# A change to a kernel

A Trainium2 kernel in raw Bass. Each change is traced through the code before it is run; then its result is given, and at the end why.

## The inputs

From the reference program:

~~~python
kernel_name = 'mk_audio_tower_d1_tok_audfeat1024_r4_4cb25a'
~~~

The reference program's inputs, by name, type and shape:

~~~text
x: float32 [32, 375, 256]
L0_tok_Wv: float32 [256, 256]
L0_tok_bv: float32 [256]
L0_tok_Wo: float32 [256, 256]
L0_tok_bo: float32 [256]
L0_tok_decay_w: float32 [32]
L0_attn_wq: float32 [256, 256]
L0_attn_bq: float32 [256]
L0_attn_wk: float32 [256, 256]
L0_attn_bk: float32 [256]
L0_attn_wv: float32 [256, 256]
L0_attn_bv: float32 [256]
L0_attn_wo: float32 [256, 256]
L0_attn_bo: float32 [256]
L0_ffn_router_w: float32 [256, 16]
L0_ffn_wg_r: float32 [16, 256, 64]
L0_ffn_wu_r: float32 [16, 256, 64]
L0_ffn_wd_r: float32 [16, 64, 256]
L0_ffn_wg_s: float32 [2, 256, 128]
L0_ffn_wu_s: float32 [2, 256, 128]
L0_ffn_wd_s: float32 [2, 128, 256]
~~~

## The kernel

This version passes the check below. Parts that the changes do not touch are left out, as marked.

~~~python
from contextlib import ExitStack
import concourse.bass as bass
from concourse import mybir
F32 = mybir.dt.float32
F32R = mybir.dt.float32r
BF16 = mybir.dt.bfloat16
I32 = mybir.dt.int32
U32 = mybir.dt.uint32
ALU = mybir.AluOpType
ACT = mybir.ActivationFunctionType
AX = mybir.AxisListType
P = 128
# ... lines 13 to 15 left out
class Shapes:
    def __init__(self, x, decay_w, wg_r, wg_s):
        self.B, self.S_in, self.D = x.shape
        self.TAPS = decay_w.shape[0]
        self.S = self.S_in + 1
# ... lines 21 to 28 left out
        self.NS = wg_s.shape[0]
# ... lines 30 to 35 left out
        assert self.E * self.MR == 8 * P and self.NS == 2 and wg_s.shape[2] == P
# ... lines 37 to 39 left out
class SharedWeights:
    def __init__(self, sh, sb, sem, router_w, wg_s, wu_s, wd_s):
        self.sh = sh
        self.gate = sb("shared_gate", [P, 2, sh.NS, P])
        self.up = sb("shared_up", [P, 2, sh.NS, P])
        self.down = sb("shared_down", [P, sh.NS, sh.D])
        self.router = sb("w_router", [P, 2, sh.E])
        self.loaded = sem("shared_weights_loaded")
        self.LOADS = 16 * 6
        self.router_w, self.wg_s, self.wu_s, self.wd_s = router_w, wg_s, wu_s, wd_s
    def load(self, eng):
        for k in range(2):
            for dst, src in ((self.gate, self.wg_s), (self.up, self.wu_s)):
                eng.dma_start(dst[:, k, :, :], src.rearrange("n (k p) m -> k p n m", k=2)[k])\
                    .then_inc(self.loaded, 16)
        eng.dma_start(self.down[:, :, :], self.wd_s.rearrange("n m d -> m n d")).then_inc(self.loaded, 16)
        eng.dma_start(self.router[:, :, :], self.router_w.rearrange("(k p) e -> p k e", k=2)).then_inc(self.loaded, 16)
def attention_phase(nc, sem, sh, front, experts, h2_dram, x_sorted, y_sorted, pages_cleared,
                    x, tok_Wv, tok_bv, tok_Wo, tok_bo, decay_w, wq, bq, wk, bk, wv, bv, wo, bo):
    S, D, NT, T, B = sh.S, sh.D, sh.NT, sh.T, sh.B
    BAND = P + sh.TAPS
    GROUPS, UNITS = 4, 7
# ... lines 62 to 65 left out
    with ExitStack() as ctx:
        def sb(name, shape, dt=F32):
            return ctx.enter_context(nc.sbuf_tensor(name, shape, dt))
        bank = [ctx.enter_context(nc.psum_tensor(f"bank{i}", [P, BANK], F32)) for i in range(8)]
# ... lines 70 to 80 left out
        w_mix = [sb(f"w_mix_{s}", [P, 2, D], F32R) for s in ("hi", "lo")]
        w_q = [sb(f"w_q_{s}", [P, 2, D], F32R) for s in ("hi", "lo")]
        w_k = [sb(f"w_k_{s}", [P, 2, D], F32R) for s in ("hi", "lo")]
        w_v = [sb(f"w_v_{s}", [P, 2, D], F32R) for s in ("hi", "lo")]
# ... lines 85 to 91 left out
        q_flat, k_flat, mixed, *nT = front
# ... lines 93 to 102 left out
        q_rows = [sb(f"q_rows{p}", [P, 8, S], F32R) for p in range(2)]
        k_rows = [sb(f"k_rows{p}", [P, 8, S], F32R) for p in range(2)]
        val = [sb(f"val{p}", [P, NT, 8, 64]) for p in range(2)]
        neg_max = sb("neg_max", [P, NT, 2, 8])
        maxT = [sb(f"maxT_{s}", [8, 2, S], F32R) for s in ("hi", "lo")]
# ... lines 108 to 117 left out
        rows_cleared = sem("rows_cleared")
        val_cleared = sem("val_cleared")
        rows_loaded = [[sem(f"rows_loaded{p}_{h}") for h in range(2)] for p in range(2)]
        max_loaded = [[sem(f"max_loaded{p}_{h}") for h in range(2)] for p in range(2)]
# ... lines 122 to 147 left out
        raw = {n: flat0[:, 512 * i:512 * (i + 1)].rearrange("p (k d) -> p k d", k=2)
               for i, n in enumerate(("wq", "wk", "wv", "tv", "to"))}
        perm = {n: flat1[:, 512 * i:512 * (i + 1)].rearrange("p (k d) -> p k d", k=2)
                for i, n in enumerate(("wq", "wk"))}
# ... lines 152 to 159 left out
        bias_row = {n: resid[0][0:1, i, :] for i, n in enumerate(("wq", "wk"))}
        bias_perm = {n: out_rows[0][0:1, i, :] for i, n in enumerate(("wq", "wk"))}
# ... lines 162 to 167 left out
        with nc.Block() as block:
# ... lines 169 to 185 left out
            def _(eng):
# ... lines 187 to 214 left out
            def _(eng):
# ... lines 216 to 222 left out
                for c in range(2):
                    rows = slice(64 * c, 64 * c + 64)
                    eng.wait_ge(idents, 1 + 4 * c)
                    for h in range(2):
                        eng.affine_select(out=own_row[rows, h, :], in_=own_row[rows, h, :],
                                          compare_op=ALU.not_equal, fill=1.0, base=64 * h, pattern=[[-1, P]],
                                          channel_multiplier=1).then_inc(idents, 1)
                        eng.affine_select(out=causal[rows, h, :, :], in_=causal[rows, h, :, :],
                                          compare_op=ALU.is_ge, fill=MASKED, base=64 * h,
                                          pattern=[[0, 4], [-1, P]], channel_multiplier=1).then_inc(idents, 1)
                eng.wait_ge(idents, 9)
# ... lines 234 to 244 stand in the diff
                eng.wait_ge(mix_loaded, MIX_LOADS)
                for i in range(2):
                    for j in range(2):
                        last = eng.transpose(bank[j][:, i * P:(i + 1) * P],
                                             raw["to"][:, i, j * P:(j + 1) * P], ident[:, :])
                last.then_inc(toT_ps, 1)
                eng.wait_ge(toT_sb, 1)
                for j in range(2):
# ... lines 253 to 260 left out
                for i, n in enumerate(("wq", "wk")):
# ... lines 262 to 266 left out
            def _(eng):
# ... lines 268 to 286 left out
                for j in range(2):
                    link(eng.tensor_copy(w_mix[0][:, j, :], bank[2 + j][:, 0:D]))
                    link(eng.tensor_tensor(w_mix[1][:, j, :], bank[2 + j][:, 0:D], w_mix[0][:, j, :].bitcast(F32),
                                           ALU.subtract))
                link(eng.tensor_tensor(bias_mix[:, :], bank[4][:, 0:D], bo_b, ALU.add))
                eng.wait_ge(qkv_loaded, QKV_LOADS)
                for n, scale in (("wq", sh.HD ** -0.5), ("wk", 1.0)):
                    for e in range(2):
                        for h in range(2):
                            for k in range(2):
                                dst = perm[n][:, k, 128 * e + 64 * h:128 * e + 64 * h + 64]
                                src = raw[n][:, k, 128 * h:128 * h + 128].rearrange("p (j e f) -> p j e f", j=4, e=2)
                                eng.tensor_scalar(dst.rearrange("p (f j) -> p j f", j=4), src[:, :, e, :],
                                                  scale, None, ALU.mult)
                            dst = bias_perm[n][:, 128 * e + 64 * h:128 * e + 64 * h + 64]
                            src = bias_row[n][:, 128 * h:128 * h + 128].rearrange("p (j e f) -> p j e f", j=4, e=2)
                            last = eng.tensor_scalar(dst.rearrange("p (f j) -> p j f", j=4), src[:, :, e, :],
# ... lines 304 to 306 left out
                for full, (hi, lo) in ((perm["wq"], w_q), (perm["wk"], w_k), (raw["wv"], w_v)):
                    link(eng.tensor_copy(hi[:, :, :], full))
                    link(eng.tensor_tensor(lo[:, :, :], full, hi[:, :, :].bitcast(F32), ALU.subtract))
# ... lines 310 to 318 left out
        class Step:
            def __init__(self, b, i, first_dense):
# ... lines 321 to 328 left out
                self.dense = {n: first_dense + k for k, n in enumerate(names)}
# ... lines 330 to 336 left out
            def at(self, stage_shift, per, c):
                return (self.b + stage_shift) * per + c + self.i * (2 * per)
# ... lines 339 to 367 left out
        LAST_UNIT = GROUPS * UNITS - 1
# ... lines 369 to 373 left out
        with nc.Block() as block:
            @block.tensor
            def _(eng):
# ... lines 377 to 383 left out
                def split_product(out, pairs):
                    terms = [(a[i], m[j]) for a, m in pairs for i, j in ((0, 0), (0, 1), (1, 0))]
                    for n, (a, m) in enumerate(terms):
                        last = eng.matmul(out, a, m, start=(n == 0), stop=(n == len(terms) - 1),
                                          skip_group_check=True)
                    return last
                def split_rows(bank_, out, pairs, first):
                    terms = [(a[i], m[j]) for a, m in pairs for i, j in ((0, 0), (0, 1), (1, 0))]
                    for n, (a, m) in enumerate(terms):
                        last = eng.matmul(out, a, m, start=(first and n == 0), stop=(n == len(terms) - 1),
# ... lines 394 to 407 left out
                def by_token(st, name, tiles, lhs, rhs):
                    ps = open_bank(st, name)
                    for n, t in enumerate(tiles):
# ... lines 411 to 419 left out
                def normed_T(st, j):
                    ps = open_bank(st, f"nT{j}")
# ... lines 422 to 427 left out
                def query_key(st, name, j, w):
# ... lines 429 to 432 left out
                    src = nT[st.b % 2]
                    close(split_product(ps[:, 0:S], [([w[0][:, k, j * P:(j + 1) * P], w[1][:, k, j * P:(j + 1) * P]],
                                                      [src[0][:, k, :], src[1][:, k, :]]) for k in range(2)]))
                def values(st, n):
                    by_token(st, f"val{n}", [(0, 1), (2,)][n], nT[(st.b + 1) % 2], w_v)
                def out_rows_(st, n):
# ... lines 439 to 441 left out
                    for m, t in enumerate([(0, 1), (2,)][n]):
# ... lines 443 to 447 left out
                def max_T(st, half, shift):
                    ps = open_bank(st, f"maxT{half}")
                    eng.wait_ge(max_taken, st.at(shift, GROUPS * UNITS, 2 * UNITS * (half + 1)))
# ... lines 451 to 454 left out
                def open_max(st, g, u):
# ... lines 456 to 458 left out
                    if not (st.b + 1 == 0 and isinstance(st.i, int) and n < 3):
                        eng.wait_ge(max_taken, st.at(1, GROUPS * UNITS, n + 1 - units_since_same_bank(n)))
                def scores_for_max(st, g, u, m):
                    ps = max_bank(g * UNITS + u)
                    t, heads = MAX_UNITS[u]
                    q, k = q_rows[(st.b + 1) % 2], k_rows[(st.b + 1) % 2]
                    w = KEYS_OF[t]
                    rows, slot = slice(64 * (g % 2), 64 * (g % 2) + 64), 4 * (g // 2) + heads[m]
                    last = eng.matmul(ps[0:T[t], m * w:(m + 1) * w], q[rows, slot, t * P:t * P + T[t]],
                                      k[rows, slot, 0:w], start=False, stop=(m == len(heads) - 1),
# ... lines 469 to 471 left out
                def hide_later_keys(g, u):
# ... lines 473 to 475 left out
                    rows = slice(64 * (g % 2), 64 * (g % 2) + 64)
                    for h in range(2):
                        part, first = min(64, d - 64 * h), 64 * h
                        dst = ps[0:d, 0:m * w].rearrange("q (m w) -> q m w", w=w)[:, :, t * P + first:t * P + d]
                        group = slice(rows.start, rows.start + part)
                        eng.matmul(dst, own_row[group, h, 0:d], causal[group, h, 0:m, first:d],
                                   start=(h == 0), stop=False, skip_group_check=True)
                def open_exp(st, g, u):
# ... lines 484 to 486 left out
                    if not (st.b == 0 and isinstance(st.i, int) and n < 2):
                        eng.wait_ge(exp_done, st.at(0, GROUPS * UNITS, n - 1))
                def scores_for_exp(st, g, u, m):
                    ps = bank_exp[(g * UNITS + u) % 2]
                    t, heads = EXP_UNITS[u]
                    q, k = q_rows[st.b % 2], k_rows[st.b % 2]
# ... lines 493 to 511 left out
                def products_with_values(st, g, shift, t):
# ... lines 513 to 518 left out
                    if t == 0:
                        eng.wait_ge(probs_masked, st.at(shift, GROUPS * NT, g * NT + NT))
                    kk = T[t]
                    for j in range(4):
                        last = eng.matmul(bank_pv[32 * j:32 * j + 32, t * P:S],
                                          val[par][0:kk, t, 4 * (g // 2) + j, 32 * e:32 * e + 32],
# ... lines 525 to 529 left out
                def step(st):
                    for n in range(GROUPS * UNITS):
# ... lines 532 to 561 left out
            def _(eng):
                def take_hi(st, name, dst, rows=P, bias=None):
                    par, k = st.product(name)
                    eng.wait_ge(dense_done, k + 1)
                    src = bank_dense[par][0:rows, 0:S]
                    if bias is None:
                        ins = eng.activation(dst, src, ACT.Copy)
                    else:
                        ins = eng.activation(dst, src, ACT.Identity, bias=bias)
# ... lines 571 to 577 left out
                def keep(st, g, shift):
# ... lines 579 to 581 left out
                    eng.wait_ge(pv_done, st.at(shift, GROUPS, g + 1))
                    eng.activation(sum_of[e][:, :], bank_pv[:, 0:S], ACT.Copy, scale=strip_half[:, 1 - e:2 - e])
                    eng.activation(attn_of[e][:, :], bank_pv[:, 0:S], ACT.Copy, scale=strip_half[:, e:e + 1])\
                        .then_inc(odd_kept if e else even_kept, 1)
                def exps(st, g, u):
                    n = g * UNITS + u
                    if u == 0 and not (isinstance(st.i, int) and st.b == 0 and g < 2):
                        eng.wait_ge(pv_done, st.at(0, GROUPS, g - 1))
                    eng.wait_ge(exp_scores, st.at(0, GROUPS * UNITS, n + 1))
# ... lines 591 to 596 left out
                def clear_pages(st, rows):
                    cleared = rows.rearrange("r d -> (r d)").rearrange("(b p a c) -> b p a c", b=B, p=P, a=2)
# ... lines 599 to 601 left out
                def step(st):
                    for n in range(GROUPS * UNITS):
# ... lines 604 to 616 left out
                        if st.front and n in (8, 9):
                            take_hi(st, f"nT{n - 8}", nT[st.b % 2][0][:, n - 8, :])
# ... lines 619 to 636 left out
            def _(eng):
                HALF_1_AT, HALF_0_AT = (10, 11, 12, 13, 16), (22, 24, 25, 26, 27)
                HI = ["maxT1", "nT0", "nT1", "q0", "q1", "k0", "k1", "maxT0", "conv0", "conv1"]
                def take_lo(st, name, dst, hi, rows=P, bias=None):
                    par, k = st.product(name)
                    eng.wait_ge(dense_hi, st.hi_at + [m for m in HI if m in st.dense].index(name) + 1)
                    src = bank_dense[par][0:rows, 0:S]
                    if bias is None:
                        ins = eng.tensor_tensor(dst, src, hi.bitcast(F32), ALU.subtract)
                    else:
                        ins = eng.scalar_tensor_tensor(out=dst, in0=src, scalar=bias, in1=hi.bitcast(F32),
                                                       op0=ALU.add, op1=ALU.subtract)
                    ins.then_inc(dense_read, 1)
                def maxima(st, g, u):
                    n = g * UNITS + u
                    eng.wait_ge(max_scores, st.at(1, GROUPS * UNITS, n + 1))
# ... lines 653 to 655 left out
                    src = max_bank(n)[0:T[t], 0:len(heads) * w].rearrange("q (m w) -> q m w", w=w)
                    first = 4 * e + heads[0]
                    dst = neg_max[0:T[t], t, hf, first:first + len(heads)]
                    eng.tensor_reduce(dst, src, AX.X, ALU.max, negate=True).then_inc(max_taken, 1)
                def hid_out(st, n):
# ... lines 661 to 664 left out
                    for m, t in enumerate([(0, 1), (2,)][n]):
# ... lines 666 to 668 left out
                def norm_stats(st):
                    _, k = st.product("hid1")
# ... lines 671 to 676 left out
                def values(st, n):
                    par, k = st.product(f"val{n}")
                    if n == 0 and isinstance(st.i, int) and st.b == -1:
                        eng.wait_ge(val_cleared, 2)
                    eng.wait_ge(dense_done, k + 1)
                    for m, t in enumerate([(0, 1), (2,)][n]):
                        dst = val[(st.b + 1) % 2][0:T[t], t, :, :].rearrange("k a (q f) -> k a q f", q=4)[:, :, 0::3, :]
                        src = bank_dense[par][0:T[t], m * D:(m + 1) * D].rearrange("k (a e f) -> k a e f", e=2, f=16)
                        b = bias_v[0:T[t], :].rearrange("k (a e f) -> k a e f", e=2, f=16)
                        last = eng.tensor_tensor(dst, src, b, ALU.add)
                    last.then_inc(dense_read, 1)
                def out_sum(st, n):
# ... lines 689 to 694 left out
                    for m, t in enumerate([(0, 1), (2,)][n]):
# ... lines 696 to 709 left out
                def step(st):
                    for n in range(GROUPS * UNITS):
# ... lines 712 to 724 left out
                        if st.front and n in (9, 10):
                            j = n - 9
                            take_lo(st, f"nT{j}", nT[st.b % 2][1][:, j, :], nT[st.b % 2][0][:, j, :])
# ... lines 728 to 740 left out
                            j = n - 25
                            take_lo(st, f"conv{j}", mixed[1][:, j, :], mixed[0][:, j, :])
                hi_count = [0]
                FULL_HI = len(HI)
                def counted(st):
                    st.hi_at = hi_count[0] + st.i * (2 * FULL_HI)
                    step(st)
                    hi_count[0] += len([m for m in HI if m in st.dense])
# ... lines 749 to 754 stand in the diff
                    d = T[t]
                    blk = probs[g % 2][0:d, :, OFF[t]:OFF[t] + d]
                    eng.affine_select(out=blk, in_=blk, compare_op=ALU.is_ge, fill=0.0, base=0,
                                      pattern=[[0, 4], [1, d]], channel_multiplier=-1).then_inc(probs_masked, 1)
                def norm_scale(st):
                    wait_alone(eng, moments_done, st.at(2, NT, NT), passed_pool)
                    eng.tensor_scalar(var_eps[:, :], moments[:, :, 1], EPS, None, ALU.add).then_inc(var_done, 1)
                    eng.wait_ge(var_done, st.at(2, 1, 1))
# ... lines 763 to 769 left out
                def normalise(st, half, shift):
                    if shift == 0:
                        if st.finish:
                            _, k = st.product("out1")
# ... lines 774 to 788 left out
                def residual(st):
                    par = (st.b + 1) % 2
                    eng.wait_ge(dense_read, st.read_before("hid1"))
                    if st.finish:
                        _, k = st.product("out1")
# ... lines 794 to 797 left out
                def step(st):
                    if st.front:
                        norm_scale(st)
                    for g in range(GROUPS):
# ... lines 802 to 816 left out
            def _(eng):
                def load_x(st):
# ... lines 819 to 822 left out
                    _, k = st.product("conv1")
# ... lines 824 to 830 left out
                def rows(st, half, name):
                    par = st.b % 2
                    flat, dst, order = (q_flat, q_rows, (0, 0, 1)) if name == "q" else (k_flat, k_rows, (0, 1, 0))
                    if half == 0:
                        _, k = st.product(f"{name}1")
                        wait_alone(eng, dense_read, k + 1, passed_sp)
                        if isinstance(st.i, int) and st.b == -2:
                            eng.wait_ge(rows_cleared, 4)
                    if st.attend and name == "q":
                        eng.wait_ge(exp_done, st.at(0, GROUPS * UNITS, 2 * UNITS * (half + 1)))
                    for c in range(2):
                        for n, part in enumerate(order):
                            eng.dma_start(dst[par][64 * c + 16 * n:64 * c + 16 * n + 16, 4 * half:4 * half + 4, :]
                                          .bitcast(F32),
                                          flat[part][64 * half:64 * half + 64, c, :].bitcast(F32)
                                          ).then_inc(rows_loaded[par][half], 16)
                    if name == "q":
                        for c in range(2):
                            at, slots = 64 * c + ROWS, slice(4 * half, 4 * half + 4)
                            eng.dma_start(q_rows[par][at:at + 2, slots, :].bitcast(F32),
                                          q_rows[par][at + 2:at + 4, slots, :].bitcast(F32)
                                          ).then_inc(rows_loaded[par][half], 16)
                def max_rows(st, half, shift):
                    par = (st.b + shift) % 2
                    _, k = st.product(f"maxT{half}")
                    eng.wait_ge(dense_read, k + 1)
                    for c in range(2):
                        for part in range(2):
                            row_ = 64 * c + ROWS + part
                            eng.dma_start(q_rows[par][row_:row_ + 1, 4 * half:4 * half + 4, :].bitcast(F32),
                                          maxT[part][4 * c:4 * c + 4, half, :].bitcast(F32)).then_inc(max_loaded[par][half], 16)
                def load_experts(st):
# ... lines 863 to 865 left out
                    experts.load(eng)
                def store(st):
# ... lines 868 to 870 left out
                    _, k = st.product("out1")
# ... lines 872 to 875 left out
                def step(st):
# ... lines 877 to 880 left out
                    if st.front:
                        rows(st, 0, "q")
                        rows(st, 0, "k")
# ... lines 884 to 889 left out
                    if st.front:
                        rows(st, 1, "q")
                        rows(st, 1, "k")
# ... lines 893 to 896 left out
class Step:
# ... lines 898 to 900 left out
    def runs(self, shift, count):
        return not self.static or 0 <= self.b + shift < count
    def before(self, shift, n):
        return self.static and self.b + shift < n
    def at(self, shift, per=1, c=0):
        return (self.b + shift) * per + c + self.i * (self.unroll * per)
    def turn(self, shift, ring, per, c=0):
        return ((self.b + shift) // ring) * per + c + self.i * (self.unroll // ring * per)
def routing_phase(nc, sem, sh, experts, routed, base, h2_dram, x_sorted, route_dram, page_dram):
    D, E, NS = sh.D, sh.E, sh.NS
    TOKENS = sh.B * sh.S
    TILES = 4
    PAGE = sh.PAGE
    GROUPS = -(-TOKENS // (TILES * P))
    FULL = TOKENS // (TILES * P)
    REST = (TOKENS - FULL * TILES * P) // P
    assert GROUPS == FULL + 1 and REST == 2
# ... lines 918 to 920 left out
    assert LATE - 1 + 5 < FULL and LATE + routed.PIECES <= GROUPS + 1
    def group_rows(rows):
        whole = rows[0:FULL * TILES * P, :].rearrange("(g p t) f -> g p t f", p=P, t=TILES)
        rest = rows[FULL * TILES * P:, :].rearrange("(p t) f -> p t f", t=REST)
        def of(st, shift):
            return rest if st.static and st.b + shift == FULL else whole[st.at(shift)]
        return of
    def tiles(st, shift):
        return REST if st.static and st.b + shift == FULL else TILES
    def rows_of(st, shift, first, n):
        return base[:, bass.ds(st.at(shift, TILES, first), n), :]
    with ExitStack() as ctx:
        def sb(name, shape, dt=F32):
            return ctx.enter_context(nc.sbuf_tensor(name, shape, dt))
        bank = [ctx.enter_context(nc.psum_tensor(f"rbank{i}", [P, BANK], F32)) for i in range(8)]
        bank_gate, bank_up, bank_small, bank_y, bank_T = bank[0:2], bank[2], bank[3], bank[4:6], bank[6:8]
        ps_logits = bank_small[:, 0:TILES * E].rearrange("p (t e) -> p t e", e=E)
        ps_rank = bank_small[:, TILES * E:2 * TILES * E].rearrange("p (t e) -> p t e", e=E)
        ps_total = bank_small[:, 2 * TILES * E:2 * TILES * E + E]
        ident = sb("r_ident", [P, P])
        earlier = sb("earlier", [P, P], BF16)
        every = sb("every", [P, P], BF16)
        minus_half = sb("r_minus_half", [P, TILES])
        expert_no = sb("expert_no", [P, TILES, 2, E])
# ... lines 945 to 951 stand in the diff
        rstd = [sb(f"r_rstd{p}", [P, TILES]) for p in range(2)]
# ... lines 953 to 959 stand in the diff
        top_no = sb("top_no", [P, TILES, 8], U32)
        top_nof = sb("top_nof", [P, TILES, 2])
        chosen_of = [sb(f"chosen_of{p}", [P, TILES, 2, E]) for p in range(2)]
        chosen = sb("chosen", [P, TILES, E], BF16)
        shifted = sb("shifted", [P, TILES, E + 2])
        exps = [sb(f"exps{p}", [P, TILES, E + 2]) for p in range(2)]
        all_sum = sb("all_sum", [P, TILES])
        top_sum = sb("top_sum", [P, TILES])
# ... lines 968 to 994 left out
        scattered = [sem(f"scattered{p}") for p in range(4)]
        pages_stored = sem("pages_stored")
        stats_done = sem("r_stats_done")
        moments_done = sem("r_moments_done")
        var_done = sem("r_var_done")
        rstd_done = sem("r_rstd_done")
        scaled_done = sem("scaled_done")
        shift_done = sem("shift_done")
# ... lines 1003 to 1008 stand in the diff
        chosen_done = sem("chosen_done")
        shifted_done = sem("shifted_done")
        exps_done = sem("exps_done")
        ranked = sem("ranked")
        state_step = sem("state_step")
        slot_step = sem("slot_step")
        weight_step = sem("weight_step")
        route_done = sem("route_done")
        gate_done = sem("r_gate_done")
        up_done = sem("r_up_done")
        tanh_done = sem("r_tanh_done")
        gated_done = sem("r_gated_done")
        hidden_done = sem("r_hidden_done")
# ... lines 1022 to 1027 left out
        def run_steps(eng, step_fn):
            for b in range(-3, LOOP_FROM):
                step_fn(Step(b))
            with eng.Fori(0, LOOPS) as i:
                for k in range(UNROLL):
                    step_fn(Step(LOOP_FROM + k, i, UNROLL))
            for b in range(LOOP_FROM + UNROLL * LOOPS, GROUPS + 1):
                step_fn(Step(b))
        with nc.Block() as block:
            @block.tensor
# ... lines 1038 to 1045 stand in the diff
                    for t in range(tiles(st, 1)):
                        for k in range(2):
# ... lines 1048 to 1076 stand in the diff
                        last.then_inc(T_done, 1)
                def down(st, c):
                    if c == 0 and not st.before(0, 1):
                        eng.wait_ge(y_read, st.at(0))
                    eng.wait_ge(hidden_done, st.at(0, 2, c + 1))
                    for t in range(tiles(st, 0)):
                        last = eng.matmul(bank_y[t // 2][:, t % 2 * D:(t % 2 + 1) * D],
                                          hidden[c][:, t * P:(t + 1) * P], experts.down[:, c, :],
                                          start=(c == 0 and t % 2 == 0), stop=(c == 1), skip_group_check=True)
# ... lines 1086 to 1098 left out
                def step(st):
                    if st.runs(1, GROUPS):
                        router(st)
                    opens = st.static and st.b == 0
                    if st.runs(0, GROUPS):
                        if not opens:
                            gate(st, 0)
                            up(st, 0)
                            gate(st, 1)
                        up(st, 1)
                    if st.runs(2, GROUPS):
                        normed_T(st)
                    if st.static and st.b == -1:
                        gate(st, 0, 1)
                        up(st, 0, 1)
                        gate(st, 1, 1)
                    if st.runs(0, GROUPS):
                        down(st, 0)
                    if st.runs(1, GROUPS):
                        ranks(st)
                    if st.runs(0, GROUPS):
                        down(st, 1)
# ... lines 1121 to 1126 stand in the diff
                    if not st.before(2, 4):
                        eng.wait_ge(scattered[(st.b + 2) % 4], st.turn(2, 4, 16 * 2 * TILES))
                    for t in range(tiles(st, 2)):
                        last = eng.activation(normed[(st.b + 2) % 4][:, t:t + 1, :], rows_of(st, 2, t, 1), ACT.Identity,
                                              bias=shift_by[par][:, t:t + 1], scale=rstd[par][:, t:t + 1])
                    last.then_inc(normed_done, 1)
                def keep_logits(st):
                    n = tiles(st, 1)
                    eng.wait_ge(logits_done, st.at(1, 1, 1))
                    if not st.before(1, 1):
                        eng.wait_ge(shifted_done, st.at(1))
                    eng.activation(logits[:, 0:n, :], ps_logits[:, 0:n, :], ACT.Copy).then_inc(logits_kept, 1)
                def tanh_of(st, c):
# ... lines 1140 to 1151 stand in the diff
                    if not st.before(1, 2):
                        eng.wait_ge(weight_step, st.at(-1, WEIGHT, WEIGHT))
                    eng.activation(exps[(st.b + 1) % 2][:, 0:n, :], shifted[:, 0:n, :], ACT.Exp).then_inc(exps_done, 1)
                def step(st):
                    if st.runs(2, GROUPS):
                        normalise(st)
                    if st.runs(1, GROUPS):
                        keep_logits(st)
                    if st.runs(0, GROUPS):
                        tanh_of(st, 0)
                        tanh_of(st, 1)
                    if st.runs(2, GROUPS):
                        keep_T(st, 0)
                        keep_T(st, 1)
                    if st.runs(1, GROUPS):
                        exps_of(st)
                run_steps(eng, step)
# ... lines 1169 to 1174 stand in the diff
                    eng.wait_ge(h2_loaded[(st.b + 3) % 4], st.turn(3, 4, 16, 16))
                    for t in range(tiles(st, 3)):
                        last = eng.bn_stats(stats[:, t, :], rows_of(st, 3, t, 1).rearrange("p t d -> p (t d)"))
                    last.then_inc(stats_done, 1)
                def moments_of(st):
                    if not st.before(3, 1):
                        eng.wait_ge(shift_done, st.at(3))
                    wait_alone(eng, stats_done, st.at(3, 1, 1), passed_dve)
# ... lines 1183 to 1185 left out
                def gated_of(st, c):
                    n = tiles(st, 0) * P
                    eng.wait_ge(tanh_done, st.at(0, 2, c + 1))
                    eng.scalar_tensor_tensor(out=gated[c][:, 0:n], in0=tanh[c][:, 0:n], scalar=1.0,
                                             in1=bank_gate[c][:, 0:n], op0=ALU.add, op1=ALU.mult).then_inc(gated_done, 1)
                def hidden_of(st, c):
                    n = tiles(st, 0) * P
                    eng.wait_ge(up_done, st.at(0, 2, c + 1))
                    if c == 0 and not st.before(0, 1):
                        eng.wait_ge(down_done, st.at(0))
                    eng.wait_ge(gated_done, st.at(0, 2, c + 1))
                    eng.scalar_tensor_tensor(out=hidden[c][:, 0:n], in0=gated[c][:, 0:n], scalar=0.5,
                                             in1=bank_up[:, 0:n], op0=ALU.mult, op1=ALU.mult).then_inc(hidden_done, 1)
                def result(st, half):
# ... lines 1200 to 1203 left out
                    rows = rows_of(st, -1, 2 * half, 2).rearrange("p t d -> p (t d)")
                    last = eng.tensor_tensor(rows, bank_y[half][:, 0:2 * D], rows, ALU.add)
# ... lines 1206 to 1235 left out
                def shift_logits(st):
# ... lines 1237 to 1239 left out
                    eng.tensor_tensor(shifted[:, 0:n, 0:E], logits[:, 0:n, :],
                                      top[:, 0:n, 0:1].broadcast_to([P, n, E]), ALU.subtract)
                    eng.tensor_tensor(shifted[:, 0:n, E:E + 2], top[:, 0:n, 0:2],
                                      top[:, 0:n, 0:1].broadcast_to([P, n, 2]), ALU.subtract).then_inc(shifted_done, 1)
# ... lines 1244 to 1271 left out
                def move_end(st):
                    eng.scalar_tensor_tensor(out=moved_end[:, :], in0=given[st.b % 2][:, :], scalar=float(PAGE),
                                             in1=page_end[:, :], op0=ALU.mult, op1=ALU.subtract).then_inc(state_step, 1)
# ... lines 1275 to 1346 left out
                def step(st):
                    group, nxt = st.runs(0, GROUPS), st.runs(1, GROUPS)
                    ahead, done = st.runs(3, GROUPS), st.runs(-1, GROUPS)
# ... lines 1350 to 1394 left out
                    if group:
                        slot_sums(st)
                    if done:
                        result(st, 1)
                    if group:
                        slots(st)
                    if nxt:
                        shift_logits(st)
# ... lines 1403 to 1408 stand in the diff
                wait_alone(eng, state_step, STATE * GROUPS, passed_dve)
                eng.tensor_reduce(pages_f[:, :], passed[:, :, :], AX.X, ALU.add).then_inc(page_step, 1)
                eng.wait_ge(page_step, 1)
                eng.tensor_copy(pages_i[:, :], pages_f[:, :]).then_inc(page_step, 1)
                eng.wait_ge(page_step, 2)
                eng.tensor_scalar(page_expert[:, :], pages_i[:, :], E - 1, None, ALU.bitwise_and).then_inc(page_step, 1)
            @block.gpsimd
            def _(eng):
# ... lines 1417 to 1459 left out
                def step(st):
                    if st.runs(3, GROUPS):
                        norm_scale(st)
                    if st.runs(0, GROUPS):
# ... lines 1464 to 1466 left out
            def _(eng):
# ... lines 1468 to 1479 left out
                def step(st):
                    if st.runs(5, GROUPS):
                        load_h2(st, 5)
                    if st.runs(0, GROUPS):
# ... lines 1484 to 1491 left out
                for par in range(2):
                    eng.wait_ge(route_stored[par], 16 * (GROUPS // 2))
                for p in range(4):
                    whole, left = (GROUPS // 4, 0) if p < 3 else (GROUPS // 4 - 1, 32 * REST)
                    eng.wait_ge(scattered[p], 32 * TILES * whole + left)
class RoutedWeights:
    def __init__(self, sh, sb, sem, wg_r, wu_r, wd_r):
        self.gate_up = sb("w_gate_up", [P, 2, sh.E, 2 * sh.MR])
        self.down = [sb(f"w_down_{n}", [P, sh.E, sh.D]) for n in ("first", "second")]
        self.loaded = sem("routed_weights_loaded")
        self.PIECES = 6
        self.LOADS = 16 * self.PIECES
# ... lines 1504 to 1506 left out
    def load(self, eng, piece):
        wg_r, wu_r, wd_r = self.sources
        MR = self.sh.MR
        if piece < 4:
            n, k = divmod(piece, 2)
            eng.dma_start(self.gate_up[:, k, :, MR * n:MR * (n + 1)],
                          (wg_r, wu_r)[n].rearrange("e (k p) m -> k p e m", k=2)[k]).then_inc(self.loaded, 16)
        else:
            n = piece - 4
            eng.dma_start(self.down[n][64 * n:64 * n + 64, :, :], wd_r.rearrange("e m d -> m e d"))\
                .then_inc(self.loaded, 16)
def pages_phase(nc, sem, sh, routed, base, x_sorted, y_sorted, route_dram, page_dram, out_rows):
    D, E, MR = sh.D, sh.E, sh.MR
    FOURS = sh.PAGES // 4
    BATCHES = sh.B * sh.S // (2 * P)
# ... lines 1522 to 1524 left out
    RING = 4
# ... lines 1526 to 1530 left out
    def page_rows(rows):
        return rows.rearrange("(q a p) d -> q p a d", a=4, p=P)
    def batch_rows(rows):
        whole = rows[0:(BATCHES - 1) * 2 * P, :].rearrange("(g p h t) f -> g h p (t f)", p=P, h=2, t=2)
        rest = rows[(BATCHES - 1) * 2 * P:, :].rearrange("(p t) f -> p (t f)", t=2)
        def of(st, shift):
            if st.static and st.b + shift == BATCHES - 1:
                return rest
            return whole[st.turn(shift, 2, 1)][(st.b + shift) % 2]
# ... lines 1540 to 1542 left out
    with ExitStack() as ctx:
        def sb(name, shape, dt=F32):
            return ctx.enter_context(nc.sbuf_tensor(name, shape, dt))
        bank = [ctx.enter_context(nc.psum_tensor(f"pbank{i}", [P, BANK], F32)) for i in range(8)]
        bank_T, bank_gu, bank_h, bank_y = bank[0:2], bank[2:4], bank[4:6], bank[6:8]
# ... lines 1548 to 1550 left out
        xT = [[sb(f"xT{p}_{h}", [P, 2, 2 * P]) for h in range(2)] for p in range(2)]
        tanh = sb("p_tanh", [P, 4, MR])
        gated = sb("p_gated", [P, 4, MR])
# ... lines 1554 to 1571 left out
        gated_done = sem("p_gated_done")
        hidden_done = sem("p_hidden_done")
# ... lines 1574 to 1587 left out
        with nc.Block() as block:
            @block.tensor
            def _(eng):
                expert_no = [[eng.alloc_register(f"expert{p}_{a}") for a in range(4)] for p in range(2)]
                eng.wait_ge(p_consts, 1)
                eng.wait_ge(pages_loaded, 16)
                eng.wait_ge(routed.loaded, routed.LOADS)
# ... lines 1595 to 1598 left out
                def transposes(st):
                    rows = x_rows[(st.b + 2) % RING]
                    eng.wait_ge(x_loaded[(st.b + 2) % RING], st.turn(2, RING, 16, 16))
                    for h in range(2):
                        if not st.before(2, 1):
                            eng.wait_ge(xT_done, st.at(2, 2, h - 1))
                        for n in range(2):
                            for k in range(2):
                                last = eng.transpose(bank_T[h][:, k * 2 * P + n * P:k * 2 * P + (n + 1) * P],
                                                     rows[:, 2 * h + n, k * P:(k + 1) * P], ident[:, :])
                        last.then_inc(T_done, 1)
                def gate_up(st):
                    par = (st.b + 1) % 2
                    if not st.before(1, 2):
                        eng.wait_ge(hidden_done, st.at(0))
# ... lines 1614 to 1623 left out
                def hidden_T(st):
                    if not st.before(0, 2):
                        eng.wait_ge(hT_kept, st.at(-1))
                    eng.wait_ge(hidden_done, st.at(0, 1, 1))
# ... lines 1628 to 1642 left out
                def step(st):
                    if st.runs(0, FOURS):
                        hidden_T(st)
                    if st.runs(1, FOURS):
                        gate_up(st)
                    if st.runs(2, FOURS):
                        transposes(st)
                    if st.runs(0, FOURS):
                        down(st)
                    if st.runs(2, FOURS):
# ... lines 1653 to 1655 left out
            def _(eng):
                def keep_hT(st):
# ... lines 1658 to 1660 left out
                    eng.activation(hT[st.b % 2][:, :], bank_h[st.b % 2][:, 0:2 * P], ACT.Copy).then_inc(hT_kept, 1)
                def tanh_of(st):
                    par = (st.b + 1) % 2
                    eng.wait_ge(gate_up_done, st.at(1, 1, 1))
                    if not st.before(1, 1):
                        eng.wait_ge(gated_done, st.at(1))
                    gate = bank_gu[par][:, :].rearrange("p (n h m) -> p n h m", h=2, m=MR)[:, :, 0, :]
                    eng.activation(tanh[:, :, :], gate, ACT.Tanh, scale=0.5).then_inc(tanh_done, 1)
                def keep_xT(st, h):
# ... lines 1670 to 1673 left out
                    eng.activation(xT[par][h][:, :, :].rearrange("p k n -> p (k n)"), bank_T[h][:, :], ACT.Copy)\
                        .then_inc(xT_done, 1)
                def keep_y(st):
# ... lines 1677 to 1680 left out
                    eng.activation(y_rows[par][:, 0:3:2, :], bank_y[0][:, :].rearrange("p (t d) -> p t d", t=2),
                                   ACT.Copy).then_inc(y_kept[0], 1)
                def step(st):
                    if st.runs(0, FOURS):
                        keep_hT(st)
                    if st.runs(1, FOURS):
                        tanh_of(st)
                    if st.runs(2, FOURS):
                        keep_xT(st, 0)
                        keep_xT(st, 1)
                    if st.runs(0, FOURS):
# ... lines 1692 to 1694 left out
            def _(eng):
                def gated_of(st):
                    par = (st.b + 1) % 2
                    if not st.before(1, 1):
                        eng.wait_ge(hidden_done, st.at(1))
                    eng.wait_ge(tanh_done, st.at(1, 1, 1))
                    gate = bank_gu[par][:, :].rearrange("p (n h m) -> p n h m", h=2, m=MR)[:, :, 0, :]
                    eng.scalar_tensor_tensor(out=gated[:, :, :], in0=tanh[:, :, :], scalar=1.0, in1=gate,
                                             op0=ALU.add, op1=ALU.mult).then_inc(gated_done, 1)
                def hidden_of(st):
                    par = (st.b + 1) % 2
                    eng.wait_ge(gated_done, st.at(1, 1, 1))
                    if not st.before(1, 2):
                        eng.wait_ge(hT_done, st.at(0))
                    up = bank_gu[par][:, :].rearrange("p (n h m) -> p n h m", h=2, m=MR)[:, :, 1, :]
                    eng.scalar_tensor_tensor(out=hidden[par][:, :, :, :].rearrange("p t a m -> p (t a) m"),
                                             in0=gated[:, :, :], scalar=0.5, in1=up,
                                             op0=ALU.mult, op1=ALU.mult).then_inc(hidden_done, 1)
# ... lines 1713 to 1735 left out
                def step(st):
                    if st.runs(1, FOURS):
                        gated_of(st)
                        hidden_of(st)
                    if st.runs(0, FOURS):
                        keep_y(st)
                    if st.runs(-USED, BATCHES):
# ... lines 1743 to 1745 left out
            def _(eng):
# ... lines 1747 to 1766 left out
                def step(st):
                    if st.runs(-LAG, BATCHES):
# ... lines 1769 to 1771 left out
            def _(eng):
# ... lines 1773 to 1798 left out
                def step(st):
                    if st.runs(5, FOURS):
                        load_x(st, 5)
                    if st.runs(1 - LAG, BATCHES):
                        load_route(st)
                    if st.runs(0, FOURS):
                        store_y(st)
                    if st.runs(-USED, BATCHES):
# ... lines 1807 to 1810 left out
def audio_tower(nc, x, tok_Wv, tok_bv, tok_Wo, tok_bo, decay_w, wq, bq, wk, bk, wv, bv, wo, bo,
# ... lines 1812 to 1821 left out
    with ExitStack() as ctx:
        def sem(name):
            return ctx.enter_context(nc.semaphore(name))
        def sb(name, shape, dt=F32):
            return ctx.enter_context(nc.sbuf_tensor(name, shape, dt))
        pages_cleared = sem("pages_cleared")
        experts = SharedWeights(sh, sb, sem, router_w, wg_s, wu_s, wd_s)
        with ExitStack() as first_use:
            front = [[first_use.enter_context(nc.sbuf_tensor(f"{name}_{part}", [P, 2, sh.S], F32R))
                      for part in ("hi", "lo")] for name in ("q_flat", "k_flat", "mixed", "normedT0", "normedT1")]
            attention_phase(nc, sem, sh, front, experts, h2_dram, x_sorted, y_sorted, pages_cleared,
# ... lines 1833 to 1835 left out
        routing_phase(nc, sem, sh, experts, routed, base, h2_dram.rearrange("b s d -> (b s) d"), x_sorted,
# ... lines 1837 to 1858 left out
~~~

## The check

Each version is built for the chip and then run in the instruction-level simulator with its race detector on. The run must end, and the outputs must be finite and agree with the reference within bounds. A version can fail by a data race, a semaphore race, a deadlock, NaN or inf, wrong values, a read of memory that it has not written, or a refusal by the build. The simulator fills memory that was never written with NaN and refuses most reads of bytes that still belong to an earlier tile.

## Change 1, to the kernel above

~~~diff
--- before.py
+++ after.py
@@ -234,11 +234,6 @@
                 eng.memset(minus_half[:, :], -0.5)
                 eng.memset(zeros[:, :], 0.0)
                 eng.memset(moments[:, :, :], 1.0)
-                for p in range(2):
-                    eng.memset(k_rows[p][:, :, :].bitcast(F32), 1.0).then_inc(rows_cleared, 1)
-                    eng.memset(q_rows[p][:, :, :].bitcast(F32), 0.0).then_inc(rows_cleared, 1)
-                for p in range(2):
-                    eng.memset(val[p][:, :, :, :], 1.0).then_inc(val_cleared, 1)
             @block.tensor
             def _(eng):
                 eng.wait_ge(idents, 9)
@@ -749,6 +744,11 @@
                 run_steps(eng, counted)
             @block.gpsimd
             def _(eng):
+                for p in range(2):
+                    eng.memset(k_rows[p][:, :, :].bitcast(F32), 1.0).then_inc(rows_cleared, 1)
+                    eng.memset(q_rows[p][:, :, :].bitcast(F32), 0.0).then_inc(rows_cleared, 1)
+                for p in range(2):
+                    eng.memset(val[p][:, :, :, :], 1.0).then_inc(val_cleared, 1)
                 def mask(st, g, t):
                     last_unit = (7, 3, 1)[t]
                     wait_alone(eng, exp_done, st.at(0, GROUPS * UNITS, g * UNITS + last_unit), passed_pool)
@@ -945,7 +945,10 @@
         page_no = sb("page_no", [P, 2])
         ones = sb("r_ones", [P, E])
         normed = [sb(f"r_normed{p}", [P, TILES, D]) for p in range(4)]
-        nT = [sb(f"r_normedT{p}", [P, 2, TILES * P]) for p in range(2)]
+        nT = sb("r_normedT", [P, 2, TILES * P])
+        nT_of = [[sb(f"r_normedT{p}_{part}", [P, 2, TILES * P], F32R) for part in ("hi", "lo")] for p in range(2)]
+        w_gate = [sb(f"r_gate_{part}", [P, 2, NS, P], F32R) for part in ("hi", "lo")]
+        w_up = [sb(f"r_up_{part}", [P, 2, NS, P], F32R) for part in ("hi", "lo")]
         stats = sb("r_stats", [P, TILES, 6])
         moments = sb("r_moments", [P, TILES, 2])
         var_eps = sb("r_var_eps", [P, TILES])
@@ -953,7 +956,7 @@
         scaled_mean = sb("scaled_mean", [P, TILES])
         shift_by = [sb(f"shift_by{p}", [P, TILES]) for p in range(2)]
         tanh = [sb(f"r_tanh{c}", [P, TILES * P]) for c in range(2)]
-        gated = [sb(f"r_gated{c}", [P, TILES * P]) for c in range(2)]
+        gated = tanh
         hidden = [sb(f"r_hidden{c}", [P, TILES * P]) for c in range(2)]
         logits = sb("logits", [P, TILES, E])
         top = sb("top", [P, TILES, 8])
@@ -1003,6 +1006,10 @@
         normed_done = sem("r_normed_done")
         T_done = sem("T_done")
         nT_done = sem("nT_done")
+        nT_hi = sem("nT_hi")
+        nT_lo = sem("nT_lo")
+        w_hi = sem("r_w_hi")
+        w_lo = sem("r_w_lo")
         logits_done = sem("logits_done")
         logits_kept = sem("logits_kept")
         top_step = sem("top_step")
@@ -1038,8 +1045,9 @@
             def _(eng):
                 eng.wait_ge(r_consts, 1)
                 eng.wait_ge(experts.loaded, experts.LOADS)
+                eng.wait_ge(w_lo, 2)
                 def router(st):
-                    src = nT[(st.b + 1) % 2]
+                    src = nT
                     eng.wait_ge(nT_done, st.at(1, 2, 2))
                     if not st.before(1, 1):
                         eng.wait_ge(slot_step, st.at(0, SLOT, 1))
@@ -1048,29 +1056,30 @@
                             last = eng.matmul(ps_logits[:, t, :], src[:, k, t * P:(t + 1) * P], experts.router[:, k, :],
                                               start=(t == 0 and k == 0), stop=(k == 1), skip_group_check=True)
                     last.then_inc(logits_done, 1)
+                def split_product(out, w, c, st, shift):
+                    n = tiles(st, shift) * P
+                    rows = nT_of[(st.b + shift) % 2]
+                    terms = [(i, j, k) for k in range(2) for i, j in ((0, 0), (0, 1), (1, 0))]
+                    for m, (i, j, k) in enumerate(terms):
+                        last = eng.matmul(out[:, 0:n], w[i][:, k, c, :], rows[j][:, k, 0:n],
+                                          start=(m == 0), stop=(m == len(terms) - 1))
+                    return last
                 def gate(st, c, shift=0):
-                    src = nT[(st.b + shift) % 2]
-                    n = tiles(st, shift) * P
+                    if c == 0:
+                        eng.wait_ge(nT_lo, st.at(shift, 2, 2))
                     if not st.before(shift, 1):
                         eng.wait_ge(hidden_done, st.at(shift, 2, c - 1))
-                    for k in range(2):
-                        last = eng.matmul(bank_gate[c][:, 0:n], experts.gate[:, k, c, :], src[:, k, 0:n],
-                                          start=(k == 0), stop=(k == 1))
-                    last.then_inc(gate_done, 1)
+                    split_product(bank_gate[c], w_gate, c, st, shift).then_inc(gate_done, 1)
                 def up(st, c, shift=0):
-                    src = nT[(st.b + shift) % 2]
-                    n = tiles(st, shift) * P
                     if not (st.before(shift, 1) and c == 0):
                         eng.wait_ge(hidden_done, st.at(shift, 2, c))
-                    for k in range(2):
-                        last = eng.matmul(bank_up[:, 0:n], experts.up[:, k, c, :], src[:, k, 0:n],
-                                          start=(k == 0), stop=(k == 1))
-                    last.then_inc(up_done, 1)
+                    split_product(bank_up, w_up, c, st, shift).then_inc(up_done, 1)
                 def normed_T(st):
                     eng.wait_ge(normed_done, st.at(2, 1, 1))
                     for j in range(2):
                         if not st.before(2, 1):
                             eng.wait_ge(nT_done, st.at(2, 2, j - 1))
+                            eng.wait_ge(nT_lo, st.at(2, 2, j - 1))
                         for t in range(tiles(st, 2)):
                             last = eng.transpose(bank_T[j][:, t * P:(t + 1) * P],
                                                  normed[(st.b + 2) % 4][:, t, j * P:(j + 1) * P], ident[:, :])
@@ -1121,6 +1130,9 @@
                 run_steps(eng, step)
             @block.scalar
             def _(eng):
+                eng.wait_ge(experts.loaded, experts.LOADS)
+                for parts, whole in ((w_gate, experts.gate), (w_up, experts.up)):
+                    eng.activation(parts[0][:, :, :, :], whole[:, :, :, :], ACT.Copy).then_inc(w_hi, 1)
                 def normalise(st):
                     par = (st.b + 2) % 2
                     eng.wait_ge(shift_done, st.at(2, 1, 1))
@@ -1140,12 +1152,13 @@
                     n = tiles(st, 0) * P
                     eng.wait_ge(gate_done, st.at(0, 2, c + 1))
                     if not st.before(0, 1):
-                        eng.wait_ge(gated_done, st.at(0, 2, c - 1))
+                        eng.wait_ge(hidden_done, st.at(0, 2, c - 1))
                     eng.activation(tanh[c][:, 0:n], bank_gate[c][:, 0:n], ACT.Tanh, scale=0.5).then_inc(tanh_done, 1)
                 def keep_T(st, j):
                     n = tiles(st, 2) * P
                     eng.wait_ge(T_done, st.at(2, 2, j + 1))
-                    eng.activation(nT[st.b % 2][:, j, 0:n], bank_T[j][:, 0:n], ACT.Copy).then_inc(nT_done, 1)
+                    eng.activation(nT_of[st.b % 2][0][:, j, 0:n], bank_T[j][:, 0:n], ACT.Copy).then_inc(nT_hi, 1)
+                    eng.activation(nT[:, j, 0:n], bank_T[j][:, 0:n], ACT.Copy).then_inc(nT_done, 1)
                 def exps_of(st):
                     n = tiles(st, 1)
                     eng.wait_ge(shifted_done, st.at(1, 1, 1))
@@ -1169,6 +1182,16 @@
             @block.vector
             def _(eng):
                 eng.wait_ge(r_consts, 1)
+                for n, (parts, whole) in enumerate(((w_gate, experts.gate), (w_up, experts.up))):
+                    eng.wait_ge(w_hi, n + 1)
+                    eng.tensor_tensor(parts[1][:, :, :, :], whole[:, :, :, :], parts[0][:, :, :, :].bitcast(F32),
+                                      ALU.subtract).then_inc(w_lo, 1)
+                def keep_low(st, j):
+                    n = tiles(st, 2) * P
+                    hi, lo = nT_of[st.b % 2]
+                    eng.wait_ge(nT_hi, st.at(2, 2, j + 1))
+                    eng.tensor_tensor(lo[:, j, 0:n], bank_T[j][:, 0:n], hi[:, j, 0:n].bitcast(F32), ALU.subtract)\
+                        .then_inc(nT_lo, 1)
                 def stats_of(st):
                     if not st.before(3, 1):
                         wait_alone(eng, moments_done, st.at(3), passed_dve)
@@ -1403,6 +1426,9 @@
                     if group:
                         gated_of(st, 1)
                         hidden_of(st, 1)
+                    if st.runs(2, GROUPS):
+                        keep_low(st, 0)
+                        keep_low(st, 1)
                     if st.static and st.b in (0, 1):
                         routed.clear(eng, st.b)
                 run_steps(eng, step)
~~~

### Trace

1. Hunks in order.
- H1/H2: the GpSimd memsets of `k_rows`, `q_rows`, `val` (sems `rows_cleared`, `val_cleared`) move from the setup block to the head of the main attention block.
- H3: `nT` becomes one buffer; new `nT_of[2][hi,lo]`, `w_gate`, `w_up` in F32R.
- H4: `gated = tanh`, an alias.
- H5: new sems `nT_hi`, `nT_lo`, `w_hi`, `w_lo`.
- H6: PE waits `w_lo >= 2`; `router` reads the single `nT`.
- H7: `gate`/`up` use `split_product`, six matmuls into `bank_gate[c]`/`bank_up`; `gate` c=0 waits `nT_lo`; `normed_T` also waits `nT_lo`.
- H8: ACT copies `experts.gate/up` into the hi parts.
- H9: `tanh_of` waits `hidden_done` instead of `gated_done`; `keep_T` reads `bank_T[j]` twice.
- H10: DVE forms the lo weights; new `keep_low` reads `bank_T[j]`.
- H11: `keep_low` is called at the end of the DVE step.

2. H1/H2. Do the readers of the cleared buffers still wait? SP `rows` has `if ... st.b == -2: eng.wait_ge(rows_cleared, 4)` at half 0. DVE `values` has `wait_ge(val_cleared, 2)` at b = -1, n = 0. The increments still total 4 and 2, so the first writes into the buffers follow all the memsets. PE's reads of these buffers are in lines left out. The memsets have no waits in front of them, so they cannot join a cycle. Their six destinations are disjoint.

3. `bank_T[j]` in `keep_T` and `keep_low`. ACT issues, in order:
`activation(nT_of[..][0][:, j, 0:n], bank_T[j][:, 0:n], Copy).then_inc(nT_hi, 1)`
`activation(nT[:, j, 0:n], bank_T[j][:, 0:n], Copy).then_inc(nT_done, 1)`.
DVE `keep_low` waits `nT_hi >= st.at(2, 2, j + 1)` and then reads `bank_T[j][:, 0:n]`.
First trip, b = -2, j = 0: the wait value is (0)·2+1 = 1, met when the first activation completes. The second activation, reading the same bank on all 128 partitions and 512 columns, is next on ACT with no wait before it.

4. Is DVE held by anything else that implies `nT_done`? At b = -2, `group` (runs(0)), `nxt` (runs(1)) and `done` are false. Only the shift-3 work (`stats_of`, `moments_of`) comes before `keep_low` in the printed step. Those wait on `moments_done`, `h2_loaded`, `shift_done` and `stats_done`, and none of these follows ACT's `keep_T`. The wait on `nT_hi` is therefore the only edge, and it covers the first copy only. DVE's read of `bank_T[0]` and ACT's second read of `bank_T[0]` are not ordered against each other.

5. Are two reads harmless? The Trainium skill, PSUM — Partial Sum Buffer, states that two engines on one bank × quadrant at once raise a collision, reads against reads included, a ScalarE read with a VectorE read among the measured pairs, and that colliding readers get wrong data. This is a PSUM bank conflict. It recurs for j = 1 (wait value 2, `bank_T[1]`). In a middle trip, b = 3, the values are 11 and 12, and ACT's `keep_T` follows `tanh_of(st, 1)`. DVE arrives after `hidden_of(st, 1)`, which depends on `tanh_done` and not on `nT_done`, so the pair stays unordered there too. The attention phase differs: `take_lo` waits on `dense_hi` from the single ACT read in `take_hi`. Here a second ACT read comes after the signalled one.

6. Single `nT`: can `keep_T` at step b overwrite group b+1 while `router` reads it? `keep_T` waits `T_done >= (b+2)·2+j+1`, incremented by the last transpose of `normed_T(b)`. PE issues `router(b)` before `normed_T(b)`. The same skill page states that matmuls start and complete in program order, and a transpose is a matmul, so `router`'s reads are finished. The read side is closed by `nT_done >= (b+1)·2+2`: at b = -1 the value is 2, reached by both copies of step -2.

7. `nT_of` slots. `keep_T`/`keep_low` at step b write slot b%2 with group b+2. `gate(st, c, 0)` at step b reads slot b%2 and waits `nT_lo >= 2b+2`, that is group b, written at step b-2.
At b = -1, shift 1, the slot is 0 and the wait is 2, filled at b = -2. `nT_lo` implies hi through the `nT_hi` wait.
`up` and `gate(1)` come later in PE's queue than a `gate(0)` wait for their group. For b = 0, `up(st, 1)` relies on the wait taken at b = -1.
Overwrite: the step-b reads of slot b%2 (`gate`, `up`) all come before `normed_T(b)`, whose `T_done` gates the hi write and through `nT_hi` the lo write. At b = -1 the writes go to slot 1 while the reads use slot 0. The last group, n = 2·128 = 256, uses the same `0:n` on both sides.

8. `bank_T` reuse. `normed_T` at b = -1, j = 0, waits `nT_done >= 1` and `nT_lo >= 1`; at j = 1 it waits 2. Both readers are finished before PE rewrites the bank.

9. Alias `gated = tanh`. `gated_of` writes `tanh[c]` in place, element for element, after `tanh_done`. `hidden_of` reads it after `gated_done`. The next `tanh_of` waits `hidden_done >= 2b+c-1`: at b = 1 the values are 1 and 2, the increments of `hidden_of(0, c)`. That is the last reader, so the overwrite is ordered.

10. Deadlock. DVE `keep_low(b)` needs ACT `keep_T(b)`, which needs PE `normed_T(b)`, which needs `nT_lo` of step b-1 and `up(st,1)`, itself waiting on `hidden_done >= 2b+1`. That comes from `hidden_of(b,0)`, whose call stands in the DVE step's left-out lines; `keep_low` ends the printed step. `gate(b)` needs `nT_lo` from step b-2. ACT `exps_of(b)` follows `keep_T` and waits `shifted_done` from `shift_logits`, issued before `keep_low`. No cycle forms in the printed lines.

11. Weights. ACT waits `experts.loaded` and increments `w_hi` to 1 and then 2. DVE waits 1 and then 2, and increments `w_lo` to 2, which PE awaits. Each part is written whole before it is read. The hi/lo/F32R terms mirror `split_product` of the attention phase. `start=(m == 0)` opens one group per bank, n ≤ 512. In `keep_low` one input is in PSUM and one in SBUF, which is legal.

12. Space per partition. `nT` shrinks from 8 KiB to 4. `nT_of` adds 4×4 = 16 KiB. `w_gate`/`w_up` add 4×2 = 8 KiB. The alias frees 4 KiB. The net growth is 16 KiB. Several allocations and the size of `base` are left out, so the total cannot be formed.

13. Weighing. The one fault shown by the printed lines is step 3–5: ACT's second read and DVE's read of `bank_T[j]` have no ordering edge on any schedule, and both are first released at b = -2. A space refusal would come earlier, but nothing printed establishes it. The forecast is a PSUM bank conflict, reported as a data race.

Verdict before the run: it fails with a data race (chance of passing: 22 in 100).

### Result

The version failed with a data race.

~~~text
PsumBankConflict: PSUM bank conflict (core 0): DVE READ(rbank6) and the earlier Activation READ(rbank6) both use PSUM bank 6, partitions 0-31, and nothing orders them: the earlier instruction is Activation instruction #1640 and engine DVE is only synchronized with Activation instructions through #1639.
Prior Instruction I-7955 : ACT Activation out=[dt.float32@r_normedT_set:[[1024, 128], [1, 512]]] in=[dt.float32@rbank6_set:[[512, 128], [1, 512]], 0, 1, 0] func=ActivationFunctionType.Copy  update:S[nT_done]++1
Current Instruction I-8453 : DVE TensorTensor wait:S[nT_hi]>=1 out=[dt.float32r@r_normedT0_lo_set:[[1024, 128], [1, 512]]] in=[dt.float32@rbank6_set:[[512, 128], [1, 512]], dt.float32@r_normedT0_hi_set:[[1024, 128], [1, 512]]] op=AluOpType.subtract  update:S[nT_lo]++1
~~~

## Trying a fix

Steps 3 to 5 found it: on `rbank6`, Activation #1640 (I-7955, the copy updating `nT_done`) is unordered against DVE I-8453, whose `nT_hi>=1` covers Activation through #1639. The signal must follow both reads; reversing the copies in `keep_T` does that for both banks without another wait.

~~~diff
--- before.py
+++ after.py
@@ -1158,6 +1158,6 @@
                     n = tiles(st, 2) * P
                     eng.wait_ge(T_done, st.at(2, 2, j + 1))
+                    eng.activation(nT[:, j, 0:n], bank_T[j][:, 0:n], ACT.Copy).then_inc(nT_done, 1)
                     eng.activation(nT_of[st.b % 2][0][:, j, 0:n], bank_T[j][:, 0:n], ACT.Copy).then_inc(nT_hi, 1)
-                    eng.activation(nT[:, j, 0:n], bank_T[j][:, 0:n], ACT.Copy).then_inc(nT_done, 1)
                 def exps_of(st):
                     n = tiles(st, 1)
~~~

`nT_hi` now rises after ACT's last read of `bank_T[j]`, so `keep_low` follows both copies. PE rewrites the bank only after `nT_lo`, which follows `nT_hi`; `router` still waits for `nT_done`. Counts and space are unchanged, and no wait is added, so a new cycle is unlikely. The remaining risk is a later fault that the first stop hid, in left-out lines or in the values; the printed orderings show none. Chance of passing: 85 in 100.

The patched version passed the check.

The run confirms the reversed order in `keep_T` to the checker; the patched version was not run on a chip. The patch cures the fault and keeps all of the change. It gives up only the overlap of VectorE's read with ScalarE's second copy, which was the fault. By the same reasoning, waiting on `nT_done` in `keep_low`, with the copies in their first order, should mend it too.

## Why change 1 failed

The rule comes from the Trainium skill, PSUM — Partial Sum Buffer: two engines may not use one bank × quadrant at once, reads included. Before the change `keep_T` had one copy and no printed VectorE line read `bank_T`. On a chip the page measured status 1004 and wrong data when a ScalarE read and a VectorE read overlap; this version was not run there.

The trace in hindsight. Steps 3 and 5 decided it: the wait that leaves the second ScalarE read uncovered, and the read-against-read collision rule. Two side remarks of the trace are false, and neither bears on the verdict. Step 2 places PE's reads of the cleared buffers in lines left out, but `scores_for_max` prints reads of `q_rows` and `k_rows` and `products_with_values` a read of `val`. Steps 1 and 10 put `keep_low` at the end of the DVE step, but `routed.clear(eng, st.b)` follows it at b = 0 and 1.

Steps 2, 4 and 10 rested on left-out lines: the waits in front of PE's reads of the cleared buffers and most of the DVE step. Step 12's space doubt is settled: the version was built. No second fault showed. The patched version keeps the moved memsets, the single `nT`, the two `nT_of` slots and the `gated = tanh` alias, so the checker accepts what steps 2, 6, 7 and 9 found ordered.

To carry over. When a change makes both ScalarE and VectorE read one PSUM bank × quadrant, check that every access of one engine is ordered against every access of the other. A wait on the instruction that produced an SBUF operand is enough only if it also covers the first engine's last access there; two reads collide too.
